# Two LSTM layers with attention between them and a feed-forward output

A Trainium2 kernel in raw Bass, and a series of changes to it. Each change is traced through the code, then its result is given.

The kernel runs two LSTM layers step by step, with an attention stage that adds to `x` between them and a feed-forward block with a residual behind the second. The tensor engine adds bias, input and recurrent products into the PSUM banks `fobank` and `gibank`. The scalar engine applies sigmoid and tanh, and the vector engine runs the cell scan and writes `ring`, `h_hi` and `h_lo` for the next step. Attention projections, scores and rows share `bankY`, `bankU` and `bankV` and are slotted between the steps by `beside1`. Counting semaphores such as `h_ready`, `rows_kept`, `scores_kept` and `x2_done` order the engines, and DMA queues move rows in and out of two-slot buffers.

## The inputs

The reference program's inputs, by name, type and shape:

~~~text
x: float32 [16, 128, 128]
cond_1024: float32 [16, 128]
L0_cond_Wx: float32 [128, 512]
L0_cond_Wh: float32 [128, 512]
L0_cond_b: float32 [512]
L0_attn_W_theta: float32 [32, 128]
L0_attn_W_phi: float32 [32, 128]
L0_attn_W_g: float32 [128, 128]
L0_cond2_Wx: float32 [128, 512]
L0_cond2_Wh: float32 [128, 512]
L0_cond2_b: float32 [512]
L0_ffn_W1: float32 [128, 512]
L0_ffn_b1: float32 [512]
L0_ffn_W2: float32 [512, 128]
L0_ffn_b2: float32 [128]
~~~

## The kernel

This version passes the check below. Parts that the changes do not touch are left out, as marked.

~~~python
import math
from contextlib import ExitStack
import concourse.bass as bass
from concourse import mybir
def build(nc, x, cond, l1_wx, l1_wh, l1_b, w_theta, w_phi, w_g,
          l2_wx, l2_wh, l2_b, f_w1, f_b1, f_w2, f_b2, out):
    f32 = mybir.dt.float32
    bf16 = mybir.dt.bfloat16
    f16 = mybir.dt.float16
    ALU = mybir.AluOpType
    ACT = mybir.ActivationFunctionType
    NB, T, D = x.shape
    H = D
    LAT = w_theta.shape[0]
    P = 128
    CH = P // NB
    NCH = T // CH
    ITER = NCH // 2
    STEPS = 2 * CH
    NJ = f_w1.shape[1] // P
    WARM1 = [0, 0, 0, 0, 1, 3, 1, 3]
    WARM2 = [1, 1, 0, 1, 1, 1, 1, 1]
    GI, GF, GO, GG = range(4)
    GATES = [GF, GG, GI, GO]
    GINNER = [GG, GI]
    SC_OUT = 1.0 / math.sqrt(D)
    Z_UNIT = 2.0 ** 10
    W_LOW, W_HIGH = 2.0 ** 8, 2.0 ** 18
    i32 = mybir.dt.int32
    EXPONENT = 0x7F800000
    ctx = ExitStack()
    with ctx:
        def sb(name, shape, dt=f32):
            return ctx.enter_context(nc.sbuf_tensor(name, shape, dt))
        def ps(name):
            return ctx.enter_context(nc.psum_tensor(name, [P, 512], f32))
        def sem(name):
            return ctx.enter_context(nc.semaphore(name))
# ... lines 39 to 112 left out
        attn_w_loaded = sem("attn_w_loaded")
        proj_ready = sem("proj_ready")
        consts_ready = sem("consts_ready")
        scan_set = sem("scan_set")
# ... lines 117 to 124 left out
        h0_kept = sem("h0_kept")
        rows_kept = sem("rows_kept")
        f_ready = [sem("f_ready1"), sem("f_ready2")]
        gi_ready = [sem("gi_ready1"), sem("gi_ready2")]
        o_ready = [sem("o_ready1"), sem("o_ready2")]
        f_done = [sem("f_done1"), sem("f_done2")]
        scan_inputs = [sem("scan_inputs1"), sem("scan_inputs2")]
        h_inputs = [sem("h_inputs1"), sem("h_inputs2")]
        scale_made = [sem("scale_made1"), sem("scale_made2")]
        top_ready = [sem("top_ready1"), sem("top_ready2")]
        wh2_loaded = sem("wh2_loaded")
        units_set = sem("units_set")
        ring_cleared = sem("ring_cleared")
        o_done = [sem("o_done1"), sem("o_done2")]
        c_ready = [sem("c_ready1"), sem("c_ready2")]
        h_ready = [sem("h_ready1"), sem("h_ready2")]
        hi_ready = [sem("hi_ready1"), sem("hi_ready2")]
        lo_ready = [sem("lo_ready1"), sem("lo_ready2")]
        parts_ready = [sem("parts_ready1"), sem("parts_ready2")]
        hist_done = sem("hist_done")
        rows_ready = sem("rows_ready")
        rows_moved = [sem("rows_moved0"), sem("rows_moved1")]
        outer_ready = sem("outer_ready")
        p_kept = sem("p_kept")
        late_attn_ready = sem("late_attn_ready")
        batch_ready = sem("batch_ready")
        queries_ready = sem("queries_ready")
        queries_kept = sem("queries_kept")
        scores_ready = sem("scores_ready")
        scores_kept = sem("scores_kept")
        rows0_ready = sem("rows0_ready")
        rows0_kept = sem("rows0_kept")
        early_attn_ready = sem("early_attn_ready")
        x2_first = sem("x2_first")
        x2_done = sem("x2_done")
        xin_loaded = [sem("xin_loaded0"), sem("xin_loaded1")]
        xres_loaded = [sem("xres_loaded0"), sem("xres_loaded1")]
# ... lines 162 to 169 left out
        def gate_cols(g):
            return slice(g * H, (g + 1) * H)
        x_ctb = x.rearrange("b (c t) d -> c t b d", t=CH)
        out_tb = out.rearrange("b (c t) d -> c t b d", t=CH)
        def h_unit(layer):
            return scale[layer][:, 0:1]
        def w_unit(layer):
            return scale[layer][:, 1:2]
        def h_back(layer):
            return scale[layer][:, 2:3]
        def pair_back(layer):
            return scale[layer][:, 3:4]
        def part(layer, which, g):
            return wh_parts[layer][:, which, gate_cols(g)]
        def rest_of_first(g):
            nc.vector.scalar_tensor_tensor(out=part(0, 1, g), in0=wh[0][:, gate_cols(g)], scalar=w_unit(0),
                                           in1=part(0, 0, g), op0=ALU.mult, op1=ALU.subtract
                                           ).then_inc(parts_ready[0], 1)
        PARTS = [2 + 3, 3 + 2]
        SCALED = 10
        SET2 = 1 + 2 + 1 + 1 + 1
        def at(eng, value):
            return value if isinstance(value, int) else eng.snap(value)
        @block.sync
        def _(sp):
            sp.dma_start(x_rows[:, 0, :], x_ctb[0]).then_inc(rows_loaded[0], 16)
            sp.dma_start(cond_rows[:], cond).then_inc(cond_loaded, 16)
            sp.wait_ge(bias1_cleared, 1)
            sp.dma_start(bias[0][0:1, :], l1_b.unsqueeze(0)).then_inc(bias1_loaded, 16)
            sp.dma_start(x_rows[:, 1, :], x_ctb[1]).then_inc(rows_loaded[1], 16)
            sp.sem_inc(rows_moved[0], 32)
            sp.sem_inc(rows_moved[1], 16)
            def move_rows(c, slot):
                sp.wait_ge(rows_kept, c + 3 + (c == NCH - 1))
                sp.dma_start(rows_t[c * CH:(c + 1) * CH, :, :], rows[:, slot, :]).then_inc(rows_moved[slot], 16)
            for c in range(NCH):
                if c < NCH - 1:
                    sp.wait_ge(x_transposed, c + 1)
                    sp.dma_start(x_rows[:, c % 2, :], x_ctb[min(c + 2, NCH - 1)]).then_inc(rows_loaded[c % 2], 16)
                if c >= 1:
                    move_rows(c - 1, c % 2)
            move_rows(NCH - 1, 0)
            sp.sem_inc(y_stored[0], 16)
            sp.sem_inc(y_stored[1], 32)
            for slot in range(2):
                sp.sem_inc(xres_loaded[slot], 16)
                sp.sem_inc(xin_loaded[slot], 16)
            sp.wait_ge(x2_done, NB // 2)
            def bring(i, half):
                c = i * 2 + half
                sp.wait_ge(y_ready, c)
                sp.dma_start(xres[:, half:half + 1, :], x2T[:, bass.ds(c, 1), :]).then_inc(xres_loaded[half], 16)
                sp.wait_ge(x2_projected, c)
                sp.dma_start(xin[:, 1 - half:2 - half, :], x2T[:, bass.ds(c + 1, 1), :]
                             ).then_inc(xin_loaded[1 - half], 16)
            def store(c, slot, count):
                sp.wait_ge(y_copied, count + 1)
                sp.dma_start(out_tb[c], y_sb[:, slot, :]).then_inc(y_stored[slot], 16)
            sp.dma_start(xres[:, 1, :], x2T[:, 1, :]).then_inc(xres_loaded[1], 16)
            store(0, 0, 2)
            with sp.Fori(1, ITER) as i:
                bring(i, 0)
                c1 = sp.snap(i * 2 - 1)
                sp.wait_ge(y_copied, c1 + 3)
                sp.dma_start(out_tb[bass.ds(c1, 1)].rearrange("o t b d -> (o t) b d"), y_sb[:, 1, :]
                             ).then_inc(y_stored[1], 16)
                bring(i, 1)
                c2 = sp.snap(i * 2)
                sp.wait_ge(y_copied, c2 + 3)
                sp.dma_start(out_tb[bass.ds(c2, 1)].rearrange("o t b d -> (o t) b d"), y_sb[:, 0, :]
                             ).then_inc(y_stored[0], 16)
            store(NCH - 1, 1, NCH + 1)
            for slot in range(2):
                sp.wait_ge(y_stored[slot], 16 * (NCH // 2 + 1 + slot))
        @block.gpsimd
        def _(pool):
            nc.gpsimd.memset(ident[:], 0.0).then_inc(ident_ready, 1)
            pool.wait_ge(ident_ready, 1)
            nc.gpsimd.affine_select(out=ident[:], in_=ident[:], compare_op=ALU.not_equal, fill=1.0, base=0,
                                    pattern=[[-1, P]], channel_multiplier=1).then_inc(ident_ready, 1)
            nc.gpsimd.memset(wtp[:], 0.0).then_inc(wtp_cleared, 1)
            pool.wait_ge(wtp_cleared, 1)
            pool.dma_start(wtp[0:LAT, 0, :], w_theta).then_inc(attn_w_loaded, 16)
            pool.dma_start(wtp[0:LAT, 1, :], w_phi).then_inc(attn_w_loaded, 16)
            pool.dma_start(wg_rows[:], w_g).then_inc(attn_w_loaded, 16)
            nc.gpsimd.memset(bias[1][:], 0.0).then_inc(bias2_cleared, 1)
            pool.wait_ge(bias2_cleared, 1)
            pool.dma_start(bias[1][0:1, :], l2_b.unsqueeze(0)).then_inc(weights2_loaded, 16)
            pool.dma_start(wx[1][:], l2_wx).then_inc(weights2_loaded, 16)
            pool.dma_start(wh[1][:], l2_wh).then_inc(wh2_loaded, 16)
            pool.dma_start(w1[:], f_w1).then_inc(weights2_loaded, 16)
            pool.dma_start(w2[:], f_w2.rearrange("(j p) d -> p j d", p=P)).then_inc(weights2_loaded, 16)
            pool.dma_start(b1[:], f_b1.rearrange("(j p) -> p j", p=P),
                           allow_slow_non_contiguous=True).then_inc(weights2_loaded, 16)
            pool.dma_start(b2[:], f_b2.unsqueeze(0).broadcast_to([P, D])).then_inc(weights2_loaded, 16)
            nc.gpsimd.memset(x2T[:, NCH, :], 0.0).then_inc(set2_ready, 1)
        UP_BANKS = [bankU, cell, gibank[0], fobank[0]]
        @block.tensor
        def _(pe):
            def gate_out(p, g):
                if g in (GF, GO):
                    c0 = P * (g == GO)
                    return fobank[p][:, c0:c0 + P]
                return gibank[p][:, 0:2 * P].rearrange("p (t g b) -> p t g b", g=2, b=NB)[:, :, GINNER.index(g), :]
            def step_out(p, t, g):
                if g in (GF, GO):
                    c0 = P * (g == GO) + NB * t
                    return fobank[p][:, c0:c0 + NB]
                c0 = (2 * t + GINNER.index(g)) * NB
                return gibank[p][:, c0:c0 + NB]
            def moving(tile, g):
                return tile if g in (GF, GO) else tile.rearrange("p (t b) -> p t b", b=NB)
            def bias_gate(layer, p, g, start=None):
                return nc.tensor.matmul(gate_out(p, g), bias[layer][:, gate_cols(g)],
                                        moving(ones[:, :], g),
                                        start=g in (GF, GG) if start is None else start,
                                        stop=False, skip_group_check=True)
            def project_gate(layer, p, g, tile):
                return nc.tensor.matmul(gate_out(p, g), wx[layer][:, gate_cols(g)], moving(tile, g),
                                        start=False, stop=False, skip_group_check=True)
            def keep_warm(bank, n):
                for _ in range(n):
                    nc.tensor.matmul(bank[:, :], warm_w[:], warm_x[:], start=True, stop=True)
            def initial(layer, g):
                return nc.tensor.matmul(step_out(0, 0, g), wh[layer][:, gate_cols(g)], h0[:], start=False,
                                        stop=True, skip_group_check=True)
            def add_zeros(n):
                for _ in range(n):
                    nc.tensor.matmul(bankV[:, :], zeros[:, 0:P], warm_x[:], start=False, stop=True,
                                     skip_group_check=True)
            def top_product(layer, out, made=2):
                pe.wait_ge(scale_made[layer], made)
                nc.tensor.matmul(out, ones[:], w_diag[:], start=True, stop=True).then_inc(top_ready[layer], 1)
            def step(layer, s, count, filler=1, o_parts=None, between=None):
                p, t = s // CH, s % CH
                def passes(h, gs):
                    for g in gs:
                        for part in range(2):
                            last = nc.tensor.matmul(step_out(p, t, g), wh_parts[layer][:, part, gate_cols(g)],
                                                    h[:, (s - 1) % STEPS, :],
                                                    start=False, stop=True, skip_group_check=True)
                    return last
                pe.wait_ge(h_ready[layer], count)
                nc.tensor.matmul(step_out(p, t, GF), whf[layer][:], ring[:, (s - 1) % STEPS, :],
                                 start=False, stop=True, skip_group_check=True).then_inc(f_ready[layer], 1)
                pe.wait_ge(hi_ready[layer], count)
                passes(h_hi, [GG, GI])
                pe.wait_ge(lo_ready[layer], count)
                passes(h_lo, [GG, GI]).then_inc(gi_ready[layer], 1)
                if between:
                    between()
                add_zeros(filler)
                if o_parts:
                    pe.wait_ge(parts_ready[layer], o_parts)
                pe.wait_ge(f_done[layer], count + 1)
                passes(h_hi, [GO])
                passes(h_lo, [GO]).then_inc(o_ready[layer], 1)
            first_two = hist[:, 0:2, :].rearrange("p c n -> p (c n)")
            pe.wait_ge(consts_ready, 1)
            keep_warm(bankV, 6)
            pe.wait_ge(ident_ready, 2)
            pe.wait_ge(rows_loaded[0], 16)
            nc.tensor.transpose(bankU[:, 0:P], x_rows[:, 0, :], ident[:]).then_inc(x_transposed, 1)
            pe.wait_ge(cond_loaded, 16)
            nc.tensor.transpose(bankY[:, 0:NB], cond_rows[:], ident[0:NB, 0:NB]).then_inc(cond_transposed, 1)
            pe.wait_ge(bias_ready, 1)
            bias_gate(0, 0, GG)
            pe.wait_ge(wh1_loaded, 16)
            pe.wait_ge(h0_kept, 1)
            bias_gate(0, 0, GI)
            initial(0, GI)
            top_product(0, gibank[1][:, 0:P])
            pe.wait_ge(wh_ready, 1)
            initial(0, GG)
            pe.wait_ge(xT_kept, 1)
            pe.wait_ge(wx1_loaded, 16)
            project_gate(0, 0, GI, xT[:, 0, :])
            pe.wait_ge(wx_ready, 1)
            project_gate(0, 0, GG, xT[:, 0, :]).then_inc(gi_ready[0], 1)
            bias_gate(0, 0, GO, start=True)
            initial(0, GO)
            project_gate(0, 0, GO, xT[:, 0, :]).then_inc(o_ready[0], 1)
            pe.wait_ge(batch_ready, 1)
            nc.tensor.matmul(fobank[1][:, 0:P], batch_of[:], batch_of[:], start=True, stop=True
                             ).then_inc(cond_transposed, 1)
            pe.wait_ge(consts_ready, 2)
            nc.tensor.matmul(bankV[:, :], zeros[:, 0:P], warm_x[:], start=True, stop=True, skip_group_check=True)
            pe.wait_ge(o_done[0], 1)
            bias_gate(0, 0, GF, start=False)
            project_gate(0, 0, GF, xT[:, 0, :]).then_inc(f_ready[0], 1)
            pe.wait_ge(attn_w_loaded, 48)
            nc.tensor.matmul(bankY[:, 0:P], wtp[:, 1, :], wtp[:, 0, :], start=True, stop=True)
            nc.tensor.matmul(bankY[:, 2 * P:3 * P], wtp[:, 0, :], wtp[:, 1, :], start=True, stop=True)
            nc.tensor.transpose(bankY[:, P:2 * P], wg_rows[:], ident[:]).then_inc(proj_ready, 1)
            pe.wait_ge(ring_cleared, 2)
            def row_products(half, bank):
                nc.tensor.matmul(bank[:, 0:2 * D], ring[:, CH * half:CH * half + CH, :].rearrange("p t b -> p (t b)"),
                                 proj[:].rearrange("p a n -> p (a n)"), start=True, stop=True).then_inc(rows_ready, 1)
            def score_products(c0, keys, q0, n):
                return nc.tensor.matmul(bankY[:, 2 * P + c0:2 * P + c0 + n], keys, queries[:, q0:q0 + n],
                                        start=True, stop=True)
            def early_attention(values, c0, q0, n):
                return nc.tensor.matmul(bankV[:, q0:q0 + n], values, scores[:, c0:c0 + n],
                                        start=False, stop=True, skip_group_check=True)
            def beside1(i, s, first=False, last=False):
                p, t = s // CH, s % CH
                if t == 0:
                    pe.wait_ge(rows_loaded[1 - p], i * 16 + 16 * (p + 1))
                    nc.tensor.transpose(bankU[:, 0:P], x_rows[:, 1 - p, :], ident[:]).then_inc(x_transposed, 1)
                if s == 2 and first:
                    pe.wait_ge(rows_kept, 1)
                    pe.sem_inc(rows_ready, 1)
                if t == 0 and not (first and s == 0):
                    pe.wait_ge(rows_kept, i * 2 + (p + 1))
                    row_products(1 - p, bankY)
                if t in (0, 1):
                    for g in (GATES[0:1], GATES[1:])[t]:
                        bias_gate(int(last), 1 - p, g)
                if t == 2:
                    pe.wait_ge(xT_kept, i * 2 + (p + 2))
                    nc.tensor.matmul(bankU[:, 0:2 * P], proj_at[:], first_two, start=True, stop=True
                                     ).then_inc(queries_ready, 1)
                if t == 4:
                    pe.wait_ge(queries_kept, i * 2 + (p + 1))
                    pe.wait_ge(rows_kept, i * 2 + (p + 2))
                    score_products(0, ring[:, CH * (1 - p):CH * (2 - p), :].rearrange("p t b -> p (t b)"), 0, 2 * P
                                   ).then_inc(scores_ready, 1)
                if t == 3 and last:
                    for g in GATES[1:]:
                        initial(1, g)
                if t in (2, 3) and not last:
                    rhs = xT[:, bass.ds(i * 2 + (p + 1), 1), :].rearrange("p c n -> p (c n)")
                    for g in (GATES[0:1], GATES[1:])[t - 2]:
                        project_gate(0, 1 - p, g, rhs)
                if t == 6:
                    pe.wait_ge(scores_kept, i * 2 + (p + 1))
                    early_attention(rows[:, p, D:2 * D], 0, 0, 2 * P)
                if s == 5 and first:
                    pe.wait_ge(scale_made[1], 5)
                keep_warm(bankU, WARM1[t])
            for s in range(STEPS):
                if s == 1:
                    pe.wait_ge(parts_ready[0], 4)
                if s > 0:
                    step(0, s, s, o_parts=PARTS[0] if s == 1 else None)
                beside1(0, s, first=True)
                if s == 4:
                    top_product(1, bankU[:, 2 * P:3 * P], 4)
            with pe.Fori(1, ITER - 1) as i:
                for s in range(STEPS):
                    step(0, s, i * STEPS + s)
                    beside1(i, s)
            for s in range(STEPS):
                if s == CH:
                    pe.wait_ge(set2_ready, SET2)
                step(0, s, (ITER - 1) * STEPS + s)
                beside1(ITER - 1, s, last=s >= CH)
            last_keys = ring[:, CH:STEPS, :].rearrange("p t b -> p (t b)")
            pe.wait_ge(h_ready[0], T)
            score_products(0, last_keys, 0, P).then_inc(scores_ready, 1)
            nc.tensor.matmul(bankU[:, D:2 * D], last_keys, proj[:, 1, :], start=True, stop=True
                             ).then_inc(rows_ready, 1)
            nc.tensor.matmul(fobank[1][:, 0:D], last_keys, proj[:, 0, :], start=True, stop=True).then_inc(rows_ready, 1)
            for g in GINNER:
                bias_gate(1, 1, g)
            pe.wait_ge(scores_kept, NCH + 1)
            pe.wait_ge(rows_kept, NCH + 2)
            early_attention(rows[:, 0, D:2 * D], 0, 0, P).then_inc(early_attn_ready, 1)
            pe.wait_ge(rows_kept, NCH + 3)
            for g in (GF, GO):
                bias_gate(1, 1, g)
# ... lines 441 to 447 left out
            def outer_pair(q):
                if q >= 1:
                    pe.wait_ge(p_kept, q)
                for k in range(2):
                    last = nc.tensor.matmul(bankU[:, P * k:P * k + P],
                                            rows_t[:, 2 * q + k, 0:D], rows_t[:, 2 * q + k, D:2 * D],
                                            start=True, stop=True)
                last.then_inc(outer_ready, 1)
            LATE = T - STEPS
            def attend_pair(q):
                pe.wait_ge(p_kept, q + 1)
                if q >= 2:
                    pe.wait_ge(x2_done, q - 1)
                for k in range(2):
                    last = nc.tensor.matmul((bankV, bankY)[q % 2][:, LATE * k:LATE * k + LATE],
                                            p_batch[:, 2 * q + k, :],
                                            hist_late[:, 2 * q + k, :], start=True, stop=True)
                last.then_inc(late_attn_ready, 1)
            def between_passes(s):
                def work():
                    if s == 4:
                        pe.wait_ge(x2_first, 2)
                    if 4 <= s < CH:
                        last = project_gate(1, 1, GATES[s - 4], x2T[:, 1, :])
                        if s == CH - 1:
                            last.then_inc(x2_projected, 1)
                    if CH <= s < CH + 4:
                        bias_gate(1, 0, GATES[s - CH])
                return work
            def ffn_up(half, j, bank=bankU):
                return nc.tensor.matmul(bank[:, P * j:P * j + P],
                                        w1[:, j * P:j * P + P],
                                        ring[:, CH * half:CH * half + CH, :].rearrange("p t b -> p (t b)"),
                                        start=True, stop=True)
            def ffn_down(j):
                return nc.tensor.matmul(bankY[:, 0:D], relu[:, j, :], w2[:, j, :], start=False, stop=(j == NJ - 1))
            def residual(x2):
                return nc.tensor.matmul(bankY[:, 0:D], x2, ident[:], start=True, stop=False)
            for s in range(STEPS):
                if s > 0:
                    step(1, s, s, filler=int(s < 2 or s > 12), between=between_passes(s))
                if s == 0:
                    nc.tensor.matmul(bankU[:, 0:D], hist[:, 0, :], proj[:, 1, :], start=True, stop=True
                                     ).then_inc(rows0_ready, 1)
                    score_products(0, last_keys, P, P)
                    score_products(P, hist[:, 0, :], P, P).then_inc(scores_ready, 1)
                if s == 2:
                    pe.wait_ge(rows_moved[1], 16 * (ITER + 1))
                    pe.wait_ge(rows_moved[0], 16 * (ITER + 2))
                if 2 <= s < 2 + NB // 2:
                    outer_pair(s - 2)
                if s == 1:
                    pe.wait_ge(rows0_kept, 1)
                    pe.wait_ge(scores_kept, NCH + 2)
                    early_attention(rows[:, 0, D:2 * D], 0, P, P)
                    early_attention(rows0[:], P, P, P).then_inc(early_attn_ready, 1)
                if s == 4:
# ... lines 505 to 507 left out
                if s in (10, 11):
                    if s == 10:
                        pe.wait_ge(p_kept, NB // 2)
                    for j in (2 * s - 20, 2 * s - 19):
                        last = ffn_up(0, j)
                    if s == 11:
                        last.then_inc(hidden_ready, 2)
                if s == 13:
                    pe.wait_ge(x2_done, NB // 2)
                    for g in GATES:
                        last = project_gate(1, 0, g, x2T[:, 2, :])
                    last.then_inc(x2_projected, 1)
                if s == 14:
                    residual(x2T[:, 0, :])
                    pe.wait_ge(relu_done, 4 + 2)
                    ffn_down(0)
                    ffn_down(1)
                if s == 15:
                    pe.wait_ge(relu_done, 4 + 4)
                    ffn_down(2)
                    ffn_down(3).then_inc(y_ready, 2)
                if s in (2, 3):
                    keep_warm(bankY, 2)
                if s == 12:
                    pe.wait_ge(x2_done, NB // 2 - 1)
                    keep_warm(bankV, 2)
                if s >= 14:
                    keep_warm(bankV, 1)
            with pe.Fori(1, ITER) as i:
                for s in range(STEPS):
                    p, t = s // CH, s % CH
                    step(1, s, i * STEPS + s)
                    c = i * 2 + p
                    if t == 0:
                        for j in range(2):
                            ffn_up(1 - p, j)
                    if t == 1:
                        for j in range(2, 4):
                            last = ffn_up(1 - p, j)
                        last.then_inc(hidden_ready, 1)
                    if t == 2:
                        pe.wait_ge(xres_loaded[1 - p], i * 16 + 16)
                        pe.wait_ge(y_copied, c + 1)
# ... lines 551 to 561 left out
                    if t in (2, 3, 6, 7):
                        g = {2: GF, 3: GG, 6: GI, 7: GO}[t]
                        bias_gate(1, 1 - p, g)
                        last = project_gate(1, 1 - p, g, xin[:, 1 - p, :])
                    if t == 7:
                        last.then_inc(x2_projected, 1)
                    keep_warm(bankV, WARM2[t])
            pe.wait_ge(xres_loaded[1], 16 * (ITER + 1))
            pe.wait_ge(y_copied, NCH + 1)
# ... lines 571 to 574 left out
            for j in range(NJ):
                if j % 2 == 0:
                    pe.wait_ge(relu_done, 4 * NCH + 1 + j // 2)
                else:
                    pe.wait_ge(relu_act_done, 1 + j // 2)
                last = ffn_down(j)
            last.then_inc(y_ready, 1)
        @block.scalar
        def _(act):
            act.dma_start(wh[0][:], l1_wh).then_inc(wh1_loaded, 16)
            act.dma_start(wx[0][:], l1_wx).then_inc(wx1_loaded, 16)
            act.wait_ge(ident_ready, 2)
            nc.scalar.activation(warm[:], ident[:, 0:1], ACT.Sigmoid)
            act.wait_ge(x_transposed, 1)
            nc.scalar.mul(xT[:, 0, :], bankU[:, 0:P], Z_UNIT).then_inc(xT_kept, 1)
            act.wait_ge(cond_transposed, 1)
            nc.scalar.mul(h0[:], bankY[:, 0:NB], Z_UNIT).then_inc(h0_kept, 1)
            act.wait_ge(cond_transposed, 2)
            nc.scalar.copy(same_batch[:].rearrange("p (c n) -> p c n", c=2),
                           fobank[1][:, 0:P].unsqueeze(1).broadcast_to([P, 2, P]))
            def high_parts(layer):
                nc.scalar.mul(wh_parts[layer][:, 0, :], wh[layer][:], w_unit(layer)).then_inc(parts_ready[layer], 1)
            def keep_proj(k):
                if k == 0:
                    act.wait_ge(proj_ready, 1)
                    act.wait_ge(scale_made[0], SCALED)
                    nc.scalar.mul(proj[:, 0, :], bankY[:, 0:P], pair_back(0))
                    nc.scalar.mul(proj[:, 1, :], bankY[:, P:2 * P], h_back(0))
                else:
                    nc.scalar.mul(proj_at[:], bankY[:, 2 * P:3 * P], pair_back(0)).then_inc(rows_kept, 1)
            def set_layer2(s):
                if s == 4:
                    act.wait_ge(weights2_loaded, 96)
                    nc.scalar.mul(wx[1][:, 0:3 * H], wx[1][:, 0:3 * H], Z_UNIT).then_inc(set2_ready, 1)
                if s == 5:
# ... lines 610 to 622 left out
                if s == 15:
                    nc.scalar.mul(w1[:], w1[:], h_back(1)).then_inc(set2_ready, 1)
            def step(layer, s, n, first=False, opening=False):
                p, t = s // CH, s % CH
                n1 = n + 1
                if opening:
                    act.sem_inc(f_done[layer], 1)
                else:
                    act.wait_ge(f_ready[layer], n1)
                    nc.scalar.activation(fgate[:], fobank[p][:, NB * t:NB * t + NB],
                                         ACT.Sigmoid, scale=1.0 / Z_UNIT).then_inc(f_done[layer], 1)
                if first:
                    act.wait_ge(wh_ready, 1)
                    act.wait_ge(scale_made[0], SCALED - 2)
                    high_parts(0)
                act.wait_ge(gi_ready[layer], n1)
                nc.scalar.activation(gi_slots,
                                     gibank[p][:, 2 * NB * t:2 * NB * (t + 1)].rearrange("p (g b) -> p g b", g=2),
                                     ACT.Tanh, scale=0.5 / Z_UNIT).then_inc(scan_inputs[layer], 1)
                act.wait_ge(o_ready[layer], n1)
                nc.scalar.activation(ogate[:], fobank[p][:, P + NB * t:P + NB * t + NB],
                                     ACT.Sigmoid, scale=1.0 / Z_UNIT).then_inc(o_done[layer], 1)
                act.wait_ge(c_ready[layer], n1)
                nc.scalar.activation(tanhc, c_psum, ACT.Tanh,
                                     scale=0.5).then_inc(h_inputs[layer], 1)
            def keep_rows(slot, i, c, bank=bankY):
                act.wait_ge(rows_moved[slot], i * 16 + 16)
                act.wait_ge(rows_ready, c + 1)
                nc.scalar.copy(rows[:, slot, :], bank[:, 0:2 * D]).then_inc(rows_kept, 1)
            def beside1(i, s, first=False):
                p, t = s // CH, s % CH
                if t == 1:
                    c = at(act, i * 2 + (p + 1))
                    act.wait_ge(x_transposed, i * 2 + (p + 2))
                    nc.scalar.mul(xT[:, bass.ds(c, 1), :].rearrange("p c n -> p (c n)"),
                                  bankU[:, 0:P], Z_UNIT).then_inc(xT_kept, 1)
                if t == 2 and s == 2 and first:
                    nc.scalar.copy(rows[:, 0, :], zeros[:]).then_inc(rows_kept, 1)
                elif t == 2:
                    keep_rows(p, i, i * 2 + p)
                if t == 3:
                    act.wait_ge(queries_ready, i * 2 + (p + 1))
                    nc.scalar.copy(queries[:], bankU[:, 0:2 * P]).then_inc(queries_kept, 1)
            for s in range(STEPS):
                step(0, s, s, first=s == 0, opening=s == 0)
                beside1(0, s, first=True)
                if s < 2:
                    keep_proj(s)
                set_layer2(s)
            with act.Fori(1, ITER) as i:
                for s in range(STEPS):
                    step(0, s, i * STEPS + s)
                    beside1(i, s)
            act.wait_ge(rows_moved[0], ITER * 16 + 16)
            act.wait_ge(rows_ready, NCH + 1)
            nc.scalar.copy(rows[:, 0, D:2 * D], bankU[:, D:2 * D]).then_inc(rows_kept, 1)
            act.wait_ge(rows_ready, NCH + 2)
            nc.scalar.copy(rows[:, 0, 0:D], fobank[1][:, 0:D]).then_inc(rows_kept, 1)
            for s in range(STEPS):
                step(1, s, s, opening=s == 0)
                if s == 0:
                    act.wait_ge(rows0_ready, 1)
                    nc.scalar.copy(rows0[:], bankU[:, 0:D]).then_inc(rows0_kept, 1)
                if 2 <= s < 2 + NB // 2:
                    q = s - 2
                    act.wait_ge(outer_ready, q + 1)
                    nc.scalar.copy(p_batch[:, 2 * q:2 * q + 2, :].rearrange("p a n -> p (a n)"),
                                   bankU[:, 0:2 * D]).then_inc(p_kept, 1)
            with act.Fori(1, ITER) as i:
# ... lines 692 to 698 left out
        def _(dve):
# ... lines 700 to 702 left out
            nc.vector.memset(ones[:], Z_UNIT)
            nc.vector.memset(zeros[:], 0.0).then_inc(consts_ready, 1)
            nc.vector.memset(ring[:, CH:STEPS, :], 0.0).then_inc(ring_cleared, 1)
            nc.vector.memset(hist[:, 0:2, :], 0.0).then_inc(ring_cleared, 1)
# ... lines 707 to 710 left out
            nc.vector.tensor_copy(batch_of[:].rearrange("p (t b) -> p t b", b=NB),
                                  ident[0:NB, 0:NB].unsqueeze(1).broadcast_to([NB, CH, NB])).then_inc(batch_ready, 1)
            nc.vector.memset(scan[:], 1.0).then_inc(scan_set, 1)
            dve.wait_ge(scan_set, 1)
            nc.vector.memset(scan_mul.rearrange("p (b k) -> p b k", k=3)[:, :, 0], 0.0).then_inc(scan_set, 1)
            nc.vector.memset(fc_slots, 0.0).then_inc(scan_inputs[0], 1)
            def most_of(out, cols, layer, loaded):
                dve.wait_ge(loaded, 16)
                nc.vector.tensor_reduce(out, wh[layer][:, cols], axis=mybir.AxisListType.X, op=ALU.max,
                                        apply_absolute_value=True).then_inc(scale_made[layer], 1)
            def spread_most(layer, made):
                dve.wait_ge(scale_made[layer], made)
                nc.vector.tensor_scalar(w_diag[:], ident[:], w_most[layer][:], 1.0 / Z_UNIT, ALU.mult,
                                        ALU.mult).then_inc(scale_made[layer], 1)
            def top_of(layer, top):
                dve.wait_ge(top_ready[layer], 1)
                nc.vector.tensor_reduce(w_top[:], top, axis=mybir.AxisListType.X, op=ALU.max
                                        ).then_inc(scale_made[layer], 1)
            def power_of(layer, made):
                dve.wait_ge(scale_made[layer], made)
                nc.vector.tensor_tensor(out=w_pow[:].bitcast(i32), in0=w_top[:].bitcast(i32), in1=exponent[:],
                                        op=ALU.bitwise_and).then_inc(scale_made[layer], 1)
                dve.wait_ge(scale_made[layer], made + 1)
                nc.vector.tensor_scalar(w_pow[:], w_pow[:], W_LOW, W_HIGH, ALU.max, ALU.min
                                        ).then_inc(scale_made[layer], 1)
            def inverse_of(layer, made):
                dve.wait_ge(scale_made[layer], made)
                nc.vector.tensor_tensor(out=w_inv[:].bitcast(i32), in0=w_pow[:].bitcast(i32), in1=exponent[:],
                                        op=ALU.bitwise_xor).then_inc(scale_made[layer], 1)
            def units_of(layer, made):
                nc.vector.tensor_scalar(scale[layer][:, 0:1], w_pow[:], 2.0 ** 5 / W_LOW, None,
                                        ALU.mult).then_inc(scale_made[layer], 1)
                dve.wait_ge(scale_made[layer], made)
                nc.vector.tensor_scalar(scale[layer][:, 1:3], units[:], w_inv[:], None,
                                        ALU.mult).then_inc(scale_made[layer], 1)
            def fills_of(layer, made):
                dve.wait_ge(scale_made[layer], made)
                nc.vector.tensor_scalar(unit_fill[layer][:], ones[:, 0:NB], h_unit(layer), 1.0 / Z_UNIT,
                                        ALU.mult, ALU.mult).then_inc(scale_made[layer], 1)
                nc.vector.tensor_scalar(scale[layer][:, 3:4], h_back(layer), h_back(layer), SC_OUT,
                                        ALU.mult, ALU.mult).then_inc(scale_made[layer], 1)
# ... lines 752 to 771 left out
            rest_of_first(GG)
            def step(layer, s, n, first=False, opening=False):
                n1 = n + 1
                if not opening:
                    dve.wait_ge(f_done[layer], n1)
                    nc.vector.tensor_tensor(out=fc_slots, in0=fgate[:], in1=c_psum,
                                            op=ALU.mult).then_inc(scan_inputs[layer], 1)
                dve.wait_ge(scan_inputs[layer], n * 2 + 2)
                nc.vector.tensor_tensor_scan(out=c_scan, data0=scan_mul, data1=scan_add, initial=0.0,
                                             op0=ALU.mult, op1=ALU.add).then_inc(c_ready[layer], 1)
                if first:
                    rest_of_first(GI)
                dve.wait_ge(o_done[layer], n1)
                nc.vector.tensor_tensor(out=ogate_h[:], in0=ogate[:], in1=unit_fill[layer][:],
                                        op=ALU.mult).then_inc(h_inputs[layer], 1)
                dve.wait_ge(h_inputs[layer], n * 2 + 2)
                nc.vector.tensor_tensor(out=ring[:, s, :], in0=tanhc, in1=ogate_h[:],
                                        op=ALU.mult).then_inc(h_ready[layer], 1)
                nc.vector.tensor_tensor(out=h_hi[:, s, :], in0=tanhc, in1=ogate_h[:],
                                        op=ALU.mult).then_inc(hi_ready[layer], 1)
                dve.wait_ge(hi_ready[layer], n1)
                nc.vector.tensor_tensor(out=h_lo[:, s, :], in0=ring[:, s, :], in1=h_hi[:, s, :],
                                        op=ALU.subtract).then_inc(lo_ready[layer], 1)
                if first:
                    rest_of_first(GO)
            def keep_scores(n):
                nc.vector.tensor_tensor(out=scores[:, 0:n], in0=bankY[:, 2 * P:2 * P + n], in1=same_batch[:, 0:n],
                                        op=ALU.mult).then_inc(scores_kept, 1)
            def early_x2(c):
                dve.wait_ge(early_attn_ready, c + 1)
                nc.vector.scalar_tensor_tensor(out=x2T[:, c, :], in0=xT[:, c, :], scalar=1.0 / Z_UNIT,
                                               in1=bankV[:, P * c:P * c + P], op0=ALU.mult, op1=ALU.add
                                               ).then_inc(x2_first, 1)
# ... lines 805 to 816 left out
            def rest_of_second(cols):
                dve.wait_ge(parts_ready[1], 2)
                nc.vector.tensor_tensor(out=wh_parts[1][:, 1, cols], in0=wh_rest[:, cols], in1=wh_parts[1][:, 0, cols],
                                        op=ALU.subtract).then_inc(parts_ready[1], 1)
# ... lines 821 to 856 left out
            def late_x2(q):
                dve.wait_ge(late_attn_ready, q + 1)
                nc.vector.scalar_tensor_tensor(out=late(x2T)[:, 2 * q:2 * q + 2],
                                               in0=late(xT)[:, 2 * q:2 * q + 2], scalar=1.0 / Z_UNIT,
                                               in1=(bankV, bankY)[q % 2][:, 0:2 * (T - STEPS)].rearrange(
                                                   "p (b c t) -> p b c t", b=2, t=CH),
                                               op0=ALU.mult, op1=ALU.add).then_inc(x2_done, 1)
            def late(tile):
                return tile[:, 2:NCH, :].rearrange("p c (t b) -> p b c t", b=NB)
            dve.sem_inc(y_copied, 2)
            dve.sem_inc(relu_done, 4)
            def relu_block(j, bank=bankU):
                nc.vector.tensor_scalar(relu[:, j, :], bank[:, P * j:P * j + P],
                                        b1[:, j:j + 1], 0.0, ALU.add, ALU.max).then_inc(relu_done, 1)
# ... lines 871 to 912 left out
            dve.wait_ge(y_ready, NCH + 1)
            nc.vector.tensor_tensor(out=y_sb[:, 1, :], in0=bankY[:, 0:D], in1=b2[:], op=ALU.add).then_inc(y_copied, 1)
_INS = ['x', 'cond_1024', 'L0_cond_Wx', 'L0_cond_Wh', 'L0_cond_b', 'L0_attn_W_theta', 'L0_attn_W_phi', 'L0_attn_W_g',
        'L0_cond2_Wx', 'L0_cond2_Wh', 'L0_cond2_b', 'L0_ffn_W1', 'L0_ffn_b1', 'L0_ffn_W2', 'L0_ffn_b2']
def kernel(**inputs):
# ... lines 918 to 923 left out
    for name in _INS:
        a = _np.ascontiguousarray(inputs[name])
        arrays[f"in_{name}_dram"] = a
        args.append(nc.dram_tensor(f"in_{name}_dram", a.shape, _mybir.dt.from_np(a.dtype), kind="ExternalInput").ap())
    x = inputs['x']
    out = nc.dram_tensor("out_0_dram", tuple(x.shape), _mybir.dt.float32, kind="ExternalOutput").ap()
# ... lines 930 to 933 left out
~~~

## The check

Each version is built for the chip and then run in the instruction-level simulator with its race detector on. The run must end, and the outputs must be finite and agree with the reference within bounds. A version can fail by a data race (a PSUM bank conflict among them), a semaphore race, a deadlock, NaN or inf, wrong values, a read of memory that it has not written, or a refusal by the build. The simulator fills memory that was never written with NaN and refuses most reads of bytes that still belong to an earlier tile.

## Change 1, to the kernel above

~~~diff
--- before.py
+++ after.py
@@ -360,7 +360,10 @@
             pe.wait_ge(attn_w_loaded, 48)
             nc.tensor.matmul(bankY[:, 0:P], wtp[:, 1, :], wtp[:, 0, :], start=True, stop=True)
             nc.tensor.matmul(bankY[:, 2 * P:3 * P], wtp[:, 0, :], wtp[:, 1, :], start=True, stop=True)
-            nc.tensor.transpose(bankY[:, P:2 * P], wg_rows[:], ident[:]).then_inc(proj_ready, 1)
+            nc.tensor.transpose(bankY[:, P:2 * P], wg_rows[:], ident[:])
+            pe.wait_ge(batch_ready, 1)
+            nc.tensor.matmul(bankY[:, 3 * P:4 * P], batch_of[:], batch_of[:], start=True, stop=True
+                             ).then_inc(proj_ready, 1)
             pe.wait_ge(ring_cleared, 2)
             def row_products(half, bank):
                 nc.tensor.matmul(bank[:, 0:2 * D], ring[:, CH * half:CH * half + CH, :].rearrange("p t b -> p (t b)"),
~~~

The change adds a `batch_of` product into `bankY[:, 3 * P:4 * P]` after the `wg_rows` transpose and moves the `proj_ready` increment onto it. Two things are to be checked: whether `proj_ready` at 1 still implies that the three earlier `bankY` results are complete, and whether the added `start=True` product leaves the data in the other columns of `bankY` intact for `keep_proj`.

The products into `bankY[:, 0:P]` and `bankY[:, 2 * P:3 * P]` and the transpose into `bankY[:, P:2 * P]` are issued ahead of the `batch_of` product. The Trainium skill, page "TensorE: Matmul & The Clock Gate", says that matmuls complete in program order and that a transpose is one of them. The increment on the fourth product therefore fires with the first three done. The added `pe.wait_ge(batch_ready, 1)` asks for a count this engine already met before the `fobank[1]` product.

`bankY` has 512 fp32 columns, and the four outputs take 128 each without overlap. The Trainium skill, page "PSUM — Partial Sum Buffer", states that a first matmul clears written-bits over the bank, not data. The three earlier results are each finished by a single `start=True` product or transpose, so no later addition needs their bits.

The next write there is `score_products(0, ...)` at step 4, behind a wait for `rows_kept` at 2. `keep_proj(1)` makes the first increment and the `zeros` copy of step 2 the second, both after all three reads on the scalar engine's in-order queue.

Verdict: it passes the check.

Result: the version passed the check.

## Change 2, on top of change 1

~~~diff
--- before.py
+++ after.py
@@ -143,6 +143,7 @@
         parts_ready = [sem("parts_ready1"), sem("parts_ready2")]
         hist_done = sem("hist_done")
         rows_ready = sem("rows_ready")
+        rows_cleared = sem("rows_cleared")
         rows_moved = [sem("rows_moved0"), sem("rows_moved1")]
         outer_ready = sem("outer_ready")
         p_kept = sem("p_kept")
@@ -263,6 +264,7 @@
                            allow_slow_non_contiguous=True).then_inc(weights2_loaded, 16)
             pool.dma_start(b2[:], f_b2.unsqueeze(0).broadcast_to([P, D])).then_inc(weights2_loaded, 16)
             nc.gpsimd.memset(x2T[:, NCH, :], 0.0).then_inc(set2_ready, 1)
+            nc.gpsimd.memset(rows[:, 0, :], 0.0).then_inc(rows_cleared, 1)
         UP_BANKS = [bankU, cell, gibank[0], fobank[0]]
         @block.tensor
         def _(pe):
@@ -592,9 +594,6 @@
             nc.scalar.mul(xT[:, 0, :], bankU[:, 0:P], Z_UNIT).then_inc(xT_kept, 1)
             act.wait_ge(cond_transposed, 1)
             nc.scalar.mul(h0[:], bankY[:, 0:NB], Z_UNIT).then_inc(h0_kept, 1)
-            act.wait_ge(cond_transposed, 2)
-            nc.scalar.copy(same_batch[:].rearrange("p (c n) -> p c n", c=2),
-                           fobank[1][:, 0:P].unsqueeze(1).broadcast_to([P, 2, P]))
             def high_parts(layer):
                 nc.scalar.mul(wh_parts[layer][:, 0, :], wh[layer][:], w_unit(layer)).then_inc(parts_ready[layer], 1)
             def keep_proj(k):
@@ -660,7 +659,9 @@
                     nc.scalar.mul(xT[:, bass.ds(c, 1), :].rearrange("p c n -> p (c n)"),
                                   bankU[:, 0:P], Z_UNIT).then_inc(xT_kept, 1)
                 if t == 2 and s == 2 and first:
-                    nc.scalar.copy(rows[:, 0, :], zeros[:]).then_inc(rows_kept, 1)
+                    act.wait_ge(rows_cleared, 1)
+                    nc.scalar.copy(same_batch[:].rearrange("p (c n) -> p c n", c=2),
+                                   bankY[:, 3 * P:4 * P].unsqueeze(1).broadcast_to([P, 2, P])).then_inc(rows_kept, 1)
                 elif t == 2:
                     keep_rows(p, i, i * 2 + p)
                 if t == 3:
~~~

The change clears `rows[:, 0, :]` on `gpsimd` and moves the `same_batch` copy to step 2, reading `bankY[:, 3 * P:4 * P]` and incrementing `rows_kept`. Two things are to be checked: whether `rows_cleared` and `rows_kept` order the memset before every use of `rows[:, 0, :]`, and whether `bankY[:, 3 * P:4 * P]` stays intact until the copy that `keep_scores` depends on.

The memset of `rows[:, 0, :]` ends the `gpsimd` block, whose waits are all on its own memsets, so `rows_cleared` reaches 1. At step 2 the scalar engine waits for it and then issues the `same_batch` copy with the second `rows_kept` increment; `keep_proj(1)` made the first. Slot 0 is then read by `early_attention(rows[:, p, D:2 * D], 0, 0, 2 * P)` at step 6, behind the tensor engine's wait for `rows_kept` at 2 in step 4. `keep_rows` overwrites it one pass later on the same scalar queue. `move_rows(1, 0)` waits for `rows_kept` at 4. Each of these lies behind the memset.

The `batch_of` product in `bankY[:, 3 * P:4 * P]` carries `proj_ready`, which `keep_proj(0)` awaited on the scalar engine after step 0, so the copy finds it complete. The next product over those columns is `score_products(0, ...)` at step 4, spanning `2 * P` to `4 * P`, and its wait for `rows_kept` at 2 includes the finished copy. `keep_scores` multiplies those scores, so `same_batch` is filled before it runs.

Verdict: it passes the check.

Result: the version passed the check.

## Change 3, on top of change 2

~~~diff
--- before.py
+++ after.py
@@ -351,9 +351,6 @@
             bias_gate(0, 0, GO, start=True)
             initial(0, GO)
             project_gate(0, 0, GO, xT[:, 0, :]).then_inc(o_ready[0], 1)
-            pe.wait_ge(batch_ready, 1)
-            nc.tensor.matmul(fobank[1][:, 0:P], batch_of[:], batch_of[:], start=True, stop=True
-                             ).then_inc(cond_transposed, 1)
             pe.wait_ge(consts_ready, 2)
             nc.tensor.matmul(bankV[:, :], zeros[:, 0:P], warm_x[:], start=True, stop=True, skip_group_check=True)
             pe.wait_ge(o_done[0], 1)
@@ -659,9 +656,7 @@
                     nc.scalar.mul(xT[:, bass.ds(c, 1), :].rearrange("p c n -> p (c n)"),
                                   bankU[:, 0:P], Z_UNIT).then_inc(xT_kept, 1)
                 if t == 2 and s == 2 and first:
-                    act.wait_ge(rows_cleared, 1)
-                    nc.scalar.copy(same_batch[:].rearrange("p (c n) -> p c n", c=2),
-                                   bankY[:, 3 * P:4 * P].unsqueeze(1).broadcast_to([P, 2, P])).then_inc(rows_kept, 1)
+                    nc.scalar.copy(rows[:, 0, :], zeros[:]).then_inc(rows_kept, 1)
                 elif t == 2:
                     keep_rows(p, i, i * 2 + p)
                 if t == 3:
~~~

The change deletes the `batch_of` product into `fobank[1]` and replaces the step 2 copy into `same_batch` with a copy of `zeros` into `rows[:, 0, :]`. Two things are to be checked: whether the `gpsimd` memset of `rows[:, 0, :]` is ordered against the scalar engine's accesses to it, and whether `same_batch` is written before `keep_scores` reads it.

`nc.gpsimd.memset(rows[:, 0, :], 0.0).then_inc(rows_cleared, 1)` stays as the last instruction of the `gpsimd` block. At step 2 the scalar engine now writes the same bytes with `nc.scalar.copy(rows[:, 0, :], zeros[:])`. The diff deletes `act.wait_ge(rows_cleared, 1)`, the wait that counted this memset. What the scalar engine has met from `gpsimd` by then, such as `ident_ready` at 2 directly and `attn_w_loaded` through `proj_ready`, comes from earlier instructions. Such counts do not show that the last one has run.

Two engines thus write `rows[:, 0, :]` with no order between them, which is a data race. Both store 0.0, so on a chip the order of these two writes alone would leave the same bytes; the check rejects the missing order itself.

`same_batch` is a second fault: the deleted copy filled it in the version it starts from, and the `batch_of` product now stays in `bankY`. It is met later. `keep_scores` needs `score_products` of step 4, which waits for `rows_kept` at 2, and the racing copy carries that second increment.

Verdict: it fails with a data race.

Result: the version failed with a data race.

~~~text
RaceCondition: Single-core race (core 0)
WRITE(rows) without proper synchronization with prior op WRITE(rows) which is Pool instruction #21, but this WRITE is only synchronized with Pool instructions through #12.
Prior Instruction I-212 :  PL Memset out=[dt.float32@rows_set:[[512, 128], [1, 256]]] mode=Const constant=0  update:S[rows_cleared]++1
Current Instruction I-2173 : ACT TensorCopy out=[dt.float32@rows_set:[[512, 128], [1, 256]]] in=[dt.bfloat16@zeros_set:[[256, 128], [1, 256]]]  update:S[rows_kept]++1
~~~
